# A change to a kernel

A Trainium2 kernel in raw Bass. Each change is traced through the code before it is run; then its result is given, and at the end why.

## The inputs

From the reference program:

~~~python
kernel_name = 'mk_gnn_resnorm_d2_gnn_r8_1b3ecb'
~~~

The reference program's inputs, by name, type and shape:

~~~text
x: float32 [6250, 256]
src: int32 [200000]
dst: int32 [200000]
edge_weight: float32 [200000]
node_vec: float32 [6250]
L0_gnn_gat_w: float32 [256, 256]
L0_gnn_gat_a_src: float32 [4, 64]
L0_gnn_gat_a_tgt: float32 [4, 64]
L0_gnn_gat_b: float32 [256]
L0_gnn_ln_local_g: float32 [256]
L0_gnn_ln_local_b: float32 [256]
L0_gnn_ln_global_g: float32 [256]
L0_gnn_ln_global_b: float32 [256]
L0_gnn_ln2_g: float32 [256]
L0_gnn_ln2_b: float32 [256]
L0_gnn_in_proj_w: float32 [512, 256]
L0_gnn_conv_w: float32 [256, 4]
L0_gnn_conv_b: float32 [256]
L0_gnn_x_proj_w: float32 [48, 256]
L0_gnn_dt_proj_w: float32 [256, 16]
L0_gnn_dt_proj_b: float32 [256]
L0_gnn_A_log: float32 [256, 16]
L0_gnn_D_param: float32 [256]
L0_gnn_out_proj_w: float32 [256, 256]
L0_gnn_wl: float32 [256, 256]
L0_gnn_wg: float32 [256, 256]
L0_gnn_ff1_w: float32 [512, 256]
L0_gnn_ff1_b: float32 [512]
L0_gnn_ff2_w: float32 [256, 512]
L0_gnn_ff2_b: float32 [256]
L1_gnn_W: float32 [256, 256]
L1_gnn_b: float32 [256]
L1_gnn_gamma: float32 [256]
L1_gnn_beta: float32 [256]
~~~

## The kernel

This version passes the check below. Parts that the changes do not touch are left out, as marked.

~~~python
from contextlib import ExitStack
import concourse.bass as bass
from concourse import mybir
F32 = mybir.dt.float32
BF16 = mybir.dt.bfloat16
I32 = mybir.dt.int32
ALU = mybir.AluOpType
ACT = mybir.ActivationFunctionType
AX = mybir.AxisListType
N, E, D = 6250, 200000, 256
HEADS, HD = 4, 64
# ... lines 12 to 19 stand in the diff
DSTATE, DCONV, DTR = 16, 4, 16
CH = 500
CT = CH // TP
NCH = -(-N // CH)
HI, LO = 98, 64
NHIST = HI * LO
SPLITS = 3
EPS = 1e-5
NEG = -3.0e38
class Link:
# ... lines 30 to 35 left out
    def note(self, ins):
        self.n += 1
        ins.then_inc(self.sem, 1)
    def need(self):
        self.eng.wait_ge(self.sem, self.n)
# ... lines 41 to 43 left out
class Parts:
    def __init__(self, nc, stack, prefix):
        self.nc, self.stack, self.prefix, self.sems = nc, stack, prefix, []
    def sb(self, name, shape, dt=F32):
        return self.stack.enter_context(self.nc.sbuf_tensor(self.prefix + name, shape, dt))
    def ps(self, name, shape, dt=F32):
        return self.stack.enter_context(self.nc.psum_tensor(self.prefix + name, shape, dt))
# ... lines 51 to 56 left out
def rsqrt(v, link, out, value, half, square):
    MAGIC, STEPS = float(0x5F3759DF), 3
    link(v.tensor_scalar(out.bitcast(I32), value.bitcast(I32), 1, None, ALU.logical_shift_right))
    v.tensor_scalar(half, value, -0.5, None, ALU.mult)
    link(v.tensor_scalar(out.bitcast(I32), out.bitcast(I32), -1.0, MAGIC, ALU.mult, ALU.add))
# ... lines 62 to 65 left out
def tables_block(nc, A, S, K):
    G = 5
    GN = G * TP
    HC = 16
    HSTEPS = E // TP // HC
    with ExitStack() as stack:
        M = Parts(nc, stack, "tab_")
        gatw = M.sb("gatw", [128, 2, D])
        ablk = M.sb("ablk", [128, 2, 2 * HEADS])
        waug = M.sb("waug", [128, 2, D + 2 * HEADS])
        xt = M.sb("xt", [128, 2, 2, GN])
        rows = M.sb("rows", [TP, 2, G, D + 2 * HEADS])
        split = M.sb("split", [TP, 2, G, SPLITS, HEADS], BF16)
# ... lines 79 to 85 stand in the diff
        spanrow = M.sb("spanrow", [1, NSB])
        widest = M.sb("widest", [1, 1])
        reach = M.sb("reach", [1, 132])
        nrounds = M.sb("nrounds", [1, 1])
        srcs = M.sb("srcs", [TP, E // TP], I32)
        hi = M.sb("hi", [TP, E // TP], I32)
        lo = M.sb("lo", [TP, E // TP], I32)
        hi_b = M.sb("hi_b", [TP, E // TP], BF16)
        lo_b = M.sb("lo_b", [TP, E // TP], BF16)
# ... lines 95 to 98 left out
        pad = M.sb("pad", [NA - N, SPLITS * HEADS], BF16)
        psw = M.ps("psw", [128, 2, 2 * HEADS])
        psr = [M.ps(f"psr{j}", [TP, D + 2 * HEADS]) for j in range(G)]
        psh = M.ps("psh", [HI, LO])
        const_in, weights_in, dst_in, src_in = (M.sem(n) for n in ("const_in", "weights_in", "dst_in", "src_in"))
# ... lines 104 to 108 left out
        smax_ready, smax_out, smax_in = M.sem("smax_ready"), M.sem("smax_out"), M.sem("smax_in")
# ... lines 110 to 112 left out
        PAIRS = TILES // G // 2
        with nc.Block() as block:
            @block.sync
            def _(sp):
                for t, a in ((K.ident, A.ident), (K.iota, A.iota), (K.pidx, A.pidx), (K.steps, A.steps)):
                    sp.dma_start(t[:, :], a).then_inc(const_in, 16)
                sp.dma_start(gatw[:, :, :], A.gat_w.rearrange("(k p) n -> p k n", p=128)).then_inc(weights_in, 16)
# ... lines 120 to 126 stand in the diff
                for par in range(2):
                    sp.dma_start(xt[:, par], xT[:, :, par * GN:(par + 1) * GN]).then_inc(xt_in[par], 16)
                def step(i, last):
                    for par in range(2):
                        sp.wait_ge(proj_copied, i * (2 * G) + (par + 1) * G)
                        sp.dma_start(rows_dram[bass.ds(i * 2 + par, 1)].rearrange("a p j c -> (a p) j c"),
                                     rows[:, par, :, 0:ROW]).then_inc(rows_out[par], 16)
                        sp.wait_ge(rows_maxed, i * 2 + par + 1)
                        sp.dma_start(scores_dram[bass.ds(i * 2 + par, 1)].rearrange("a p j c -> (a p) j c"),
                                     split[:, par].rearrange("p j s h -> p j (s h)")).then_inc(scores_out[par], 16)
                        if not last:
                            sp.dma_start(xt[:, par], xT[:, :, bass.ds((i * 2 + par + 2) * GN, GN)]).then_inc(xt_in[par], 16)
                with sp.Fori(0, PAIRS - 1) as i:
                    step(i, False)
                step(PAIRS - 1, True)
                sp.wait_ge(pad_ready, 1)
                sp.dma_start(S.stgt[N:NA, :], pad[:, :]).then_inc(pad_out, 16)
                sp.wait_ge(pad_out, 16)
# ... lines 145 to 151 stand in the diff
                sp.wait_ge(span_out, 32)
                sp.dma_start(K.low[:, :], S.low.partition_broadcast(128)).then_inc(base_in, 16)
                sp.dma_start(spanrow[:, :], S.span.rearrange("(a n) -> a n", a=1)).then_inc(span_in, 16)
                sp.wait_ge(hist_ready, 1)
# ... lines 156 to 197 left out
            def _(act):
# ... lines 199 to 201 left out
                def step(i, first):
                    for par in range(2):
# ... lines 204 to 207 left out
                        for j in range(G):
                            act.wait_ge(proj_done, i * (2 * G) + par * G + j + 1)
                            act.copy(rows[:, par, j], psr[j][:, :]).then_inc(proj_copied, 1)
# ... lines 211 to 216 left out
            def _(v):
                link = Link(v, link_v)
                v.wait_ge(const_in, 64)
                v.wait_ge(dst_in, 16)
                v.tensor_reduce(lowhigh[:, 0], dst2[:, :, :], axis=AX.X, op=ALU.min)
                link(v.tensor_reduce(lowhigh[:, 1], dst2[:, :, :], axis=AX.X, op=ALU.max))
                v.tensor_tensor(span[:, :], lowhigh[:, 1], lowhigh[:, 0], ALU.subtract).then_inc(span_ready, 1)
# ... lines 224 to 230 left out
                def row_max(i, first):
                    link.restart()
                    for par in range(2):
# ... lines 234 to 242 left out
                        v.tensor_tensor(smax5[:, :, :], smax5[:, :, :], rows[:, par, :, D:D + HEADS], ALU.max).then_inc(rows_maxed, 1)
# ... lines 244 to 250 left out
                def hist_step(i, par, first):
                    if not first:
                        v.wait_ge(oh_used, i * 2 + par - 1)
                    cols = bass.ds((i * 2 + par) * HC, HC)
# ... lines 255 to 262 left out
                v.wait_ge(smax_in, 16)
# ... lines 264 to 270 left out
def ranks_block(nc, A, S, K):
    LOADS = 5
    LT = TILES // LOADS
    with ExitStack() as stack:
        M = Parts(nc, stack, "rank_")
# ... lines 276 to 279 left out
        with nc.Block() as block:
            @block.sync
            def _(sp):
                for i in range(LOADS):
                    sp.dma_start(xrows[:, i * LT:(i + 1) * LT, :],
                                 A.x[i * LT * TP:(i + 1) * LT * TP].rearrange("(t p) c -> p t c", p=TP)).then_inc(x_in[i], 16)
            @block.gpsimd
            def _(pool):
# ... lines 288 to 293 left out
                pool.wait_ge(scattered, 16 * TILES)
# ... lines 295 to 300 left out
def mamba_block(nc, A, S, K):
# ... lines 302 to 309 left out
    with ExitStack() as stack:
        M = Parts(nc, stack, "mam_")
# ... lines 312 to 324 left out
        xT = M.sb("xT", [128, 2, 2, CH])
# ... lines 326 to 383 left out
        with nc.Block() as block:
            @block.sync
            def _(sp):
                sp.dma_start(S.den, K.den[:, :]).then_inc(den_out, 16)
# ... lines 388 to 394 left out
                sp.dma_start(dt_w[:, :], A.dt_wT).then_inc(params_in, 16)
# ... lines 396 to 412 left out
                sp.dma_start(K.den[:, :], S.den).then_inc(den_back, 16)
# ... lines 414 to 527 left out
            def _(act):
# ... lines 529 to 533 left out
                def turn(i, u, on, width):
                    a, b, c, e = (i - lag for lag in range(4))
                    link.restart()
                    def copy_rows():
                        w = width(PROJECT)
                        act.wait_ge(x_turned, a + 1)
                        act.copy(xT[:, u, :, 0:w], psA[:, :, 0:w]).then_inc(xT_ready, 1)
# ... lines 541 to 657 left out
            def _(v):
# ... lines 659 to 669 left out
                def turn(i, u, on, width):
                    a, b, c, e = (i - lag for lag in range(4))
                    link.restart()
                    def rest1():
                        w = width(GATES)
                        v.wait_ge(part1_ready, b + 1)
                        v.tensor_tensor(rest[64:128, 0:w], psA[64:128, 0, 0:w], parts[64:128, 1 - u, 0:w], ALU.subtract).then_inc(rest1_ready, 1)
                    def rest2():
                        w = width(GATES)
                        v.wait_ge(part2_ready, b + 1)
                        v.tensor_tensor(rest[96:128, 0:w], rest[96:128, 0:w], parts[96:128, 1 - u, 0:w], ALU.subtract).then_inc(rest2_ready, 1)
# ... lines 681 to 714 left out
                    for n in range(DSTATE):
# ... lines 716 to 736 left out
                        if on(SCAN):
# ... lines 738 to 742 left out
                            v.tensor_tensor(hc[:, n % 2, :, 0:w], h[n % 2][:, :, 0:w], psC[:, 0:w].unsqueeze(1).to_broadcast([128, 2, w]), ALU.mult
                                            ).then_inc(hc_ready, 1)
                turns(v, turn)
        M.close()
def edge_pass(nc, A, S, K, weighted):
    CREDIT = 4
# ... lines 749 to 755 stand in the diff
    with ExitStack() as stack:
# ... lines 757 to 767 stand in the diff
        if weighted:
# ... lines 769 to 786 stand in the diff
            keycol = M.sb("keycol", [TP, TILES])
            keys = M.sb("keys", [TP, N])
# ... lines 789 to 795 stand in the diff
        tscore_in = [M.sem(f"tscore_in{i}") for i in range(2)]
        rows_in = [M.sem(f"rows_in{i}") for i in range(4)]
        base_ready, sel_ready, b_done, scored, w_ready, weighed = (
            M.sem(n) for n in ("base_ready", "sel_ready", "b_done", "scored", "w_ready", "weighed"))
# ... lines 800 to 804 left out
        rows_used = weighed if weighted else summed
        def in_rounds(eng, before, step, after):
            turns = eng.value_load(K.rounds[0:1, 0:1], min_val=1, max_val=-(-N // W))
            with eng.Fori(0, turns) as r:
                before(r)
                for u in range(4):
                    step(r * QUADS, 0, u)
                with eng.Fori(1, QUADS - 1) as q:
                    for u in range(4):
                        step(r * QUADS + q, q, u)
                for u in range(4):
                    step(r * QUADS + QUADS - 1, QUADS - 1, u)
# ... lines 817 to 822 left out
        with nc.Block() as block:
            @block.sync
            def _(sp):
# ... lines 826 to 828 left out
                def step(m, q, u):
                    s = q * 4 + u
                    n = m * 4 + u
                    hold(sp, summed, DONE(n - 4))
                    sp.dma_start(src[:, u], A.src_cols[bass.ds(s, 1)].rearrange("a p k -> (a p) k")).then_inc(src_in[u], 16)
                    sp.dma_start(dst[:, u], A.dst_cols[bass.ds(s, 1)].rearrange("a p k -> (a p) k")).then_inc(dst_in[u], 16)
# ... lines 835 to 841 stand in the diff
                if weighted:
                    sp.wait_ge(emax_ready, 1)
                    sp.dma_start(S.emax.rearrange("(p a) -> p a", a=1), emax1[:, :]).then_inc(emax_out, 16)
                    sp.wait_ge(emax_out, 16)
                    sp.dma_start(emaxall[:, :], S.emax.partition_broadcast(TP)).then_inc(emax_in, 16)
            @block.gpsimd
            def _(pool):
                pool.wait_ge(credited, 1)
                def step(m, q, u):
# ... lines 851 to 853 left out
                    for k in range(KB):
                        pool.indirect_dma_start(rows[:, u, k, :], None, table,
                                                bass.IndirectOffsetOnAxis(ap=src[:, u, k:k + 1], axis=0)).then_inc(rows_in[u], 16)
                in_rounds(pool, nothing, step, nothing)
            @block.tensor
            def _(pe):
                if weighted:
                    pe.wait_ge(key_ready, 1)
                    nc.tensor.transpose(psT[0][0:TP, 0:TILES], keyrow[:, :],
                                        K.ident[0:TILES, 0:TILES]).then_inc(col_done, 1)
                    pe.wait_ge(col_copied, 1)
                pe.wait_ge(credited, 1)
                def target_scores(m, u):
                    n = m * 4 + u
                    pe.wait_ge(sel_ready, n + 1)
# ... lines 869 to 875 stand in the diff
                    if weighted:
                        target_scores(r * QUADS, 0)
                def step(m, q, u):
                    s = q * 4 + u
                    n = m * 4 + u
                    if weighted and not (isinstance(s, int) and s == NSB - 1):
                        target_scores(m + (u + 1) // 4, (u + 1) % 4)
                    if weighted:
                        pe.wait_ge(weighed, DONE(n))
                    else:
                        pe.wait_ge(sel_ready, n + 1)
                        pe.wait_ge(rows_in[u], (m + 1) * 16 * KB)
                    pe.wait_ge(copied, DONE(n - 2))
                    for k in range(KB):
                        right = wrows[:, u % 2, k] if weighted else rows[:, u, k]
                        last = nc.tensor.matmul(psA[u % 2][:, 0:cols], sel[:, u, k], right, start=(k == 0), stop=(k == KB - 1))
# ... lines 892 to 894 left out
                    for half in range(2):
                        last = nc.tensor.transpose(psT[u % 2][:, half * W:(half + 1) * W], part[:, u % 2, half * 128:(half + 1) * 128],
                                                   K.ident[0:W, 0:W])
                    if weighted:
                        last = nc.tensor.transpose(psT[u % 2][0:HEADS + 1, 2 * W:3 * W], part[:, u % 2, D:], K.ident[0:W, 0:W])
# ... lines 900 to 902 left out
            def _(act):
                if weighted:
                    act.dma_start(degrow[:, :], S.deg[0:N].rearrange("(t p) -> t p", p=TP)).then_inc(key_parts_in, 16)
                    act.dma_start(noise[:, :], A.node_vec.rearrange("(t p) -> t p", p=TP)).then_inc(key_parts_in, 16)
                    act.dma_start(tri[:, :], A.tri).then_inc(key_parts_in, 16)
# ... lines 908 to 910 left out
                    act.copy(keycol[:, :], psT[0][0:TP, 0:TILES]).then_inc(col_copied, 1)
                    act.wait_ge(key_out, 16)
                act.wait_ge(credited, 1)
                def before(r):
                    if weighted:
                        hold(act, base_ready, r + 1)
                        act.dma_start(keys[:, :], S.key.partition_broadcast(TP)).then_inc(keys_in, 16)
                def copy_sums(n, u):
                    act.wait_ge(summed, DONE(n))
                    act.wait_ge(turned, DONE(n - 2))
                    act.copy(part[:, u % 2], psA[u % 2][:, 0:cols]).then_inc(copied, 1)
                def step(m, q, u):
                    n = m * 4 + u
                    if weighted:
                        act.wait_ge(scored, DONE(n))
                        act.wait_ge(summed, DONE(n - 2))
                        act.activation(wrows[:, u % 2, :, D:ROW], expo[:, u % 2], ACT.Exp).then_inc(w_ready, 1)
                    if not (isinstance(q, int) and q == 0 and u == 0):
                        copy_sums(n - 1, (u - 1) % 4)
                def after(r):
                    copy_sums((r + 1) * NSB - 1, 3)
                in_rounds(act, before, step, after)
            @block.vector
            def _(v):
                link = Link(v, link_v)
                for sem in (summed, b_done, copied, turned, added, scored, w_ready, weighed):
                    v.sem_inc(sem, CREDIT)
                link(v.tensor_copy(base[:, :], K.low[:, :]))
                link(v.tensor_copy(base_i[:, :], base[0:1, :]))
                v.sem_inc(base_ready, 1)
                v.sem_inc(credited, 1)
                if weighted:
                    v.wait_ge(key_parts_in, 48)
                    v.tensor_tensor(keyrow[:, :], degrow[:, :], noise[:, :], ALU.add).then_inc(key_ready, 1)
                    v.memset(wrows[:, :, :, ROW:], 1.0)
                    v.memset(emax[:, :, :], NEG)
                    v.memset(K.den[:, :], 0.0)
                    link(v.memset(K.sums[:, :, :], 0.0))
                    v.wait_ge(col_copied, 1)
                def rank_piece(t, u):
                    a, b = PIECES[u]
                    key = keycol[:, bass.ds(t, 1)]
                    link.note(v.tensor_scalar(seen[:, 0:b - a], keys[:, a:b], key, 0.0, ALU.is_lt, ALU.add,
                                              accum_out=K.smaller[:, bass.ds(t * 4 + u, 1)]))
                    if u == 3:
                        own = keys[:, bass.ds(t * TP, TP)]
                        v.tensor_scalar(lowered[:, 0], own, 2.0 ** -24, None, ALU.mult)
                        link.note(v.tensor_scalar(lowered[:, 1], own, 0.0, -1e-30, ALU.is_equal, ALU.mult))
                        link.need()
                        link(v.scalar_tensor_tensor(seen[:, 0:TP], own, key, tri[:, :], ALU.is_equal, ALU.mult,
                                                    accum_out=K.ties[:, bass.ds(t, 1)]))
                        link(v.scalar_tensor_tensor(lowered[:, 0], own, -2.0 ** -24, lowered[:, 0], ALU.mult, ALU.min))
                        link(v.tensor_tensor(own, own, lowered[:, 0], ALU.add))
                        link(v.tensor_tensor(own, own, lowered[:, 1], ALU.add))
                def select(m, s, u, stage):
                    n = m * 4 + u
# ... lines 967 to 981 stand in the diff
                            out = v.tensor_scalar(selT[:, u % 2], dstrow[:, u % 2], base[0:W, bass.ds(s, 1)], K.pidx[0:W, 0:1],
                                                  ALU.subtract, ALU.is_equal)
                        out.then_inc(sel_ready, 1)
                def scores(m, s, u, stage):
                    n = m * 4 + u
                    b = tsum[:, :, :]
                    if stage == 0:
# ... lines 989 to 995 stand in the diff
                        v.scalar_tensor_tensor(bound[:, :, :], bound[:, :, :], 0.2, bound[:, :, :], ALU.mult, ALU.max)
                        link.note(v.scalar_tensor_tensor(score[:, :, :], score[:, :, :], 0.2, score[:, :, :], ALU.mult, ALU.max))
# ... lines 998 to 1004 stand in the diff
                    return v.value_load(base_i[0:1, bass.ds(s, 1)], min_val=0, max_val=N)
                def add_sums(m, u, at):
                    n = m * 4 + u
                    hold(v, turned, DONE(n))
                    hold(v, added, DONE(n - 1))
                    there = K.sums[:, :, bass.ds(at, W)]
                    if weighted:
                        v.tensor_tensor(K.den[:, bass.ds(at, W)], K.den[:, bass.ds(at, W)], psT[u % 2][0:HEADS + 1, 2 * W:3 * W], ALU.add)
                    v.tensor_tensor(there, there, psT[u % 2][:, 0:2 * W].rearrange("p (k w) -> p k w", k=2), ALU.add).then_inc(added, 1)
                def weigh(m, s, u):
# ... lines 1015 to 1021 stand in the diff
                        for stage in range(4):
                            select(r * QUADS, u, u, stage)
                            link.need()
                    if weighted:
                        hold(v, keys_in, (r + 1) * 16)
                def step(m, q, u):
# ... lines 1028 to 1031 left out
                    for stage in range(5):
                        if weighted:
                            scores(m, s, u, stage)
                        if not (known and s >= NSB - 2):
                            select(m + (u + 2) // 4, s + 2, (u + 2) % 4, stage)
                        if weighted or stage == 0:
                            link.need()
                    if weighted:
                        weigh(m, s, u)
                    at = None if known and s == 0 else window(s - 1)
                    if weighted:
                        rank_piece(q, u)
                    if at is not None:
                        add_sums(m - (1 if u == 0 else 0), (u - 1) % 4, at)
                    if known and s == NSB - 1:
# ... lines 1047 to 1052 stand in the diff
                if weighted:
                    link.restart()
                    v.tensor_reduce(emax1[:, :], emax[:, :, :], axis=AX.XY, op=ALU.max).then_inc(emax_ready, 1)
                    v.wait_ge(emax_in, 16)
                    link(v.tensor_reduce(K.emax[:, :], emaxall[:, :], axis=AX.X, op=ALU.max))
        M.close()
def nodes_block(nc, A, S, K):
    G = 2
# ... lines 1061 to 1064 left out
    assert TURNS % 4 == 0
    with ExitStack() as stack:
        M = Parts(nc, stack, "node_")
# ... lines 1068 to 1074 left out
        tsc = M.sb("tsc", [TP, 2, G, SPLITS, HEADS], BF16)
        rank = M.sb("rank", [TP, 2, G], I32)
# ... lines 1077 to 1079 left out
        den = M.sb("den", [TP, G, HEADS])
# ... lines 1081 to 1133 left out
        with nc.Block() as block:
            @block.sync
            def _(sp):
                for t, a in ((wgate[:, 0:2], A.wlT), (wgate[:, 2:4], A.wgT), (ff1[:, :, :], A.ff1_wT), (ff2[:, :, :], A.ff2_wT)):
                    sp.dma_start(t, a.rearrange("(k p) n -> p k n", p=128)).then_inc(weights_in, 16)
                sp.dma_start(ff1_b[:, :], A.ff1_b).then_inc(weights_in, 16)
                sp.dma_start(vecs[:, :, :], A.rowvecs.partition_broadcast(TP)).then_inc(weights_in, 16)
                def load(g, u):
                    sp.dma_start(x[:, u], by_group(A.x, g)).then_inc(x_in[u], 16)
                    sp.dma_start(tsc[:, u % 2].rearrange("p j s h -> p j (s h)"), by_group(S.stgt[0:N], g)).then_inc(tsc_in[u % 2], 16)
                load(0, 0)
                def turn(i, u, on):
# ... lines 1146 to 1151 left out
                    if on(FEED):
# ... lines 1153 to 1156 left out
                        with nc.allow_non_contiguous_dma(reason="one value a node"):
                            sp.dma_start(by_group(S.dinv.rearrange("(n c) -> n c", c=1), g),
                                         dinv[:, (u - FEED) % 4].unsqueeze(2)).then_inc(stored[(u - FEED) % 2], 16)
# ... lines 1160 to 1163 left out
            def _(pool):
                def turn(i, u, on):
                    if on(ENTER):
                        if later(i, 2):
                            hold(pool, rows_used, i - 1)
                        pool.tensor_copy(rank[:, u % 2], K.rank[:, bass.ds(i * G, G)]).then_inc(rank_ready, 1)
                        hold(pool, rank_ready, i + 1)
                        for j in range(G):
                            pool.indirect_dma_start(ym[:, u % 2, j, :], None, S.ys,
                                                    bass.IndirectOffsetOnAxis(ap=rank[:, u % 2, j:j + 1], axis=0)).then_inc(ym_in[u % 2], 16)
# ... lines 1174 to 1234 left out
            def _(act):
                halves = lambda t: t.rearrange("p (k n) -> p k n", k=2)
                act.wait_ge(weights_in, 96)
                def slices(g, first):
# ... lines 1239 to 1241 left out
                    act.copy(denT[:, :], K.den[:, bass.ds(g * GN, GN)]).then_inc(slices_ready, 1)
                slices(0, True)
                def turn(i, u, on):
                    if on(LEAVE):
                        g = i - LEAVE
                        hold(act, x1_turned, g + 1)
                        act.copy(K.sums[:, :, bass.ds(g * GN, GN)], halves(psT[:, 1, 0:2 * GN])).then_inc(x1_copied, 1)
# ... lines 1249 to 1254 left out
                    if on(ENTER):
                        act.wait_ge(bound_ready, i + 1)
                        act.activation(eps_e[:, :, :], den[:, :, :], ACT.Exp, scale=-1.0, bias=K.emax[:, 0:1]).then_inc(eps_ready, 1)
# ... lines 1258 to 1279 left out
            def _(v):
                link = Link(v, link_v)
                v.wait_ge(weights_in, 96)
                def vec(n):
                    return vecs[:, n].unsqueeze(1).to_broadcast([TP, G, D])
                def moments(at, t):
# ... lines 1286 to 1291 left out
                    link.note(v.tensor_scalar(var[:, at], mv[:, at, :, 1], EPS, None, ALU.add))
                def roots(first, end):
                    link.need()
                    rsqrt(v, link, rstd[:, first:end], var[:, first:end], half[:, first:end], square[:, first:end])
                def centre(at, out, t):
                    for j in range(G):
                        last = v.tensor_scalar(out[:, j], t[:, j], mv[:, at, j, 0:1], rstd[:, at, j:j + 1], ALU.subtract, ALU.mult)
                    link.note(last)
                def turn(i, u, on):
# ... lines 1301 to 1303 left out
                    xg, hag, hlg = x[:, u], ha[:, slot], hl[:, slot]
                    if on(ENTER):
                        hold(v, x_in[u], (i - u + 4) * 4)
                        hold(v, tsc_in[slot], (i - slot + 2) * 8)
# ... lines 1308 to 1314 stand in the diff
                        moments(GLOBAL, hag)
                    if on(FEED):
                        g = i - FEED
                        link(v.tensor_tensor(f[:, :, :], h[:, feed], vec(FF2_B), ALU.add))
# ... lines 1319 to 1322 left out
                    if on(ENTER):
                        hold(v, rows_turned, i + 1)
                        hold(v, eps_ready, i + 1)
                        link.note(v.tensor_scalar(var[:, DEGREE], psR[:, :, D + HEADS], 1.0, None, ALU.add))
                        v.scalar_tensor_tensor(den[:, :, :], eps_e[:, :, :], 1e-16, psR[:, :, D:D + HEADS], ALU.mult, ALU.add)
# ... lines 1328 to 1336 left out
                    if on(ENTER):
                        link.note(v.tensor_scalar(den[:, :, :], den[:, :, :], 1e-37, None, ALU.max))
                        link.need()
                        link.note(v.reciprocal(den[:, :, :], den[:, :, :]))
                        v.tensor_tensor(hag, hag, vec(LG_G), ALU.mult)
                        link.need()
                        v.tensor_tensor(pre[:, :, :].rearrange("p j (h f) -> p j h f", h=HEADS),
                                        psR[:, :, 0:D].rearrange("p j (h f) -> p j h f", h=HEADS),
                                        den[:, :, :].unsqueeze(3).to_broadcast([TP, G, HEADS, HD]), ALU.mult).then_inc(rows_used, 1)
                    if on(FEED):
                        link.need()
                        link.note(v.tensor_tensor(f[:, :, :], f[:, :, :], vec(L2_G), ALU.mult))
                    if on(ENTER):
                        hold(v, rows_used, i + 1)
                        link.note(v.tensor_tensor(pre[:, :, :], pre[:, :, :], xg, ALU.add))
# ... lines 1352 to 1392 left out
def output_block(nc, A, S, K, out):
# ... lines 1394 to 1399 left out
    with ExitStack() as stack:
        M = Parts(nc, stack, "out_")
# ... lines 1402 to 1434 left out
        with nc.Block() as block:
            @block.sync
            def _(sp):
                sp.dma_start(w[:, :, :], A.gcn_w.rearrange("(k p) n -> p k n", p=128)).then_inc(weights_in, 16)
                sp.dma_start(vec[:, :, :], A.colvecs).then_inc(weights_in, 16)
                sp.dma_start(dinv[:, :], S.dinv.partition_broadcast(128)).then_inc(dinv_in, 16)
# ... lines 1441 to 1502 left out
            def _(v):
# ... lines 1504 to 1510 left out
                def scale(c, slot):
                    v.wait_ge(o_done, c + 1)
                    v.tensor_tensor(o[:, :, bass.ds(c * CN, CN)], psO[:, slot, :, 0:CN],
                                    dinv[:, bass.ds(c * CN, CN)].unsqueeze(1).to_broadcast([128, 2, CN]), ALU.mult).then_inc(scaled, 1)
# ... lines 1515 to 1525 left out
                v.tensor_tensor(shift[:, :], vec[:, 2], shift[:, :], ALU.subtract).then_inc(norm_ready, 1)
                link.restart()
                def last_norm(q, slot):
# ... lines 1529 to 1532 left out
                    for n in range(GC):
                        c = q * GC + n
                        rows = y[:, slot, 2 * n:2 * n + 2]
                        v.wait_ge(turned, c + 1)
                        v.tensor_tensor(rows, x1[:, slot, 2 * n:2 * n + 2], psT[:, (slot + n) % 2], ALU.add).then_inc(added, 1)
# ... lines 1538 to 1546 left out
                    for t in range(GT):
                        last = v.tensor_scalar(y[:, slot, t], y[:, slot, t], mv1[:, t, 0:1], rstd1[:, t:t + 1], ALU.subtract, ALU.mult)
# ... lines 1549 to 1556 left out
def build(nc, A, out):
    S, K = Named(), Named()
    S.proj = nc.dram_tensor("proj_rows", (N, ROW), F32).ap()
    S.stgt = nc.dram_tensor("target_scores", (NA, SPLITS * HEADS), BF16).ap()
    S.smax = nc.dram_tensor("source_maxima", (TP * HEADS,), F32).ap()
    S.low = nc.dram_tensor("window_lows", (NSB,), F32).ap()
    S.span = nc.dram_tensor("superblock_widths", (NSB,), F32).ap()
    S.deg = nc.dram_tensor("out_degrees", (NHIST,), F32).ap()
    S.key = nc.dram_tensor("keys", (N,), F32).ap()
    S.rank = nc.dram_tensor("ranks", (N,), I32).ap()
    S.xs = nc.dram_tensor("ordered_rows", (N, D), F32).ap()
    S.ys = nc.dram_tensor("mamba_rows", (N, D), F32).ap()
# ... lines 1569 to 1575 stand in the diff
        K.ident = P.sb("ident", [128, 128])
        K.iota = P.sb("iota", [128, 128])
# ... lines 1578 to 1584 stand in the diff
        K.ties = P.sb("ties", [TP, TILES])
        K.sums = P.sb("sums", [128, 2, NA])
        K.den_room = P.sb("den", [128, NA])
        K.den = K.den_room[0:HEADS + 1]
        K.emax = P.sb("emax", [TP, 1])
        tables_block(nc, A, S, K)
        edge_pass(nc, A, S, K, True)
        ranks_block(nc, A, S, K)
        mamba_block(nc, A, S, K)
        nodes_block(nc, A, S, K)
        edge_pass(nc, A, S, K, False)
        output_block(nc, A, S, K, out)
class Named:
    pass
def layout(inputs):
    import numpy as np
    g = {k: np.asarray(v) for k, v in inputs.items()}
    w = {k.split("_gnn_")[1] if "_gnn_" in k else k: v for k, v in g.items()}
    t = lambda a: np.ascontiguousarray(a.T)
    a_blk = np.zeros((D, 2 * HEADS), w["gat_a_src"].dtype)
# ... lines 1605 to 1615 stand in the diff
        "a_log": halves(w["A_log"]), "d_param": halves(w["D_param"]),
        "wlT": t(w["wl"]), "wgT": t(w["wg"]), "ff1_wT": t(w["ff1_w"]), "ff2_wT": t(w["ff2_w"]),
        "ff1_b": t(w["ff1_b"].reshape(4, 128)),
        "rowvecs": np.stack([w[k] for k in ("gat_b", "ln_local_g", "ln_local_b", "ln_global_g", "ln_global_b",
                                            "ln2_g", "ln2_b", "ff2_b")]),
        "gcn_w": w["W"], "colvecs": np.ascontiguousarray(np.stack([w[k].reshape(2, 128) for k in ("b", "gamma", "beta")]).transpose(2, 0, 1)),
        "ident": np.eye(128, dtype=np.float32),
        "iota": np.tile(np.arange(128, dtype=np.float32), (128, 1)),
        "pidx": np.arange(128, dtype=np.float32)[:, None],
        "steps": (W * np.arange(132, dtype=np.float32))[None],
        "tri": np.tril(np.ones((TP, TP), np.float32), -1),
    }
def kernel(**inputs):
# ... lines 1629 to 1633 left out
    for name, a in arrays.items():
        args.__dict__[name[:-2]] = nc.dram_tensor(name, a.shape, mybir.dt.from_np(a.dtype), kind="ExternalInput").ap()
    out = nc.dram_tensor("out_d", (N, D), F32, kind="ExternalOutput").ap()
# ... lines 1637 to 1639 left out
~~~

## The check

Each version is built for the chip and then run in the instruction-level simulator with its race detector on. The run must end, and the outputs must be finite and agree with the reference within bounds. A version can fail by a data race, a semaphore race, a deadlock, NaN or inf, wrong values, a read of memory that it has not written, or a refusal by the build. The simulator fills memory that was never written with NaN and refuses most reads of bytes that still belong to an earlier tile.

## Change 1, to the kernel above

~~~diff
--- before.py
+++ after.py
@@ -12,8 +12,10 @@
 TP = 125
 TILES = N // TP
 KB = 8
-EDGES_SB = KB * TP
-NSB = E // EDGES_SB
+EP = 128
+EDGES_SB = KB * EP
+NSB = 4 * -(-E // (4 * EDGES_SB))
+NOWHERE = 1 << 20
 W = 48
 NA = N + W + 6
 ROW = D + HEADS
@@ -79,7 +81,7 @@
         rest = M.sb("rest", [TP, G, HEADS])
         smax5 = M.sb("smax5", [TP, G, HEADS])
         smax1 = M.sb("smax1", [TP, HEADS])
-        smaxall = M.sb("smaxall", [TP, TP * HEADS])
+        smaxall = M.sb("smaxall", [EP, TP * HEADS])
         dst2 = M.sb("dst2", [NSB // 2, 2, EDGES_SB], I32)
         lowhigh = M.sb("lowhigh", [NSB // 2, 2, 2])
         span = M.sb("span", [NSB // 2, 2])
@@ -120,7 +122,7 @@
                 sp.dma_start(ablk[:, :, :], A.a_blk.rearrange("(k p) n -> p k n", p=128)).then_inc(weights_in, 16)
                 sp.dma_start(waug[:, :, 0:D], A.gat_wT.rearrange("(k p) n -> p k n", p=128)).then_inc(weights_in, 16)
                 sp.dma_start(srcs[:, :], A.src.rearrange("(p c) -> p c", p=TP)).then_inc(src_in, 16)
-                sp.dma_start(dst2[:, :, :], A.dst.rearrange("(p j e) -> p j e", j=2, e=EDGES_SB)).then_inc(dst_in, 16)
+                sp.dma_start(dst2[:, :, :], A.dst_span.rearrange("(p j e) -> p j e", j=2, e=EDGES_SB)).then_inc(dst_in, 16)
                 xT = A.xT.rearrange("(k p) n -> p k n", p=128)
                 rows_dram = S.proj.rearrange("(g j p) c -> g p j c", j=G, p=TP)
                 scores_dram = S.stgt[0:N, :].rearrange("(g j p) c -> g p j c", j=G, p=TP)
@@ -145,7 +147,7 @@
                 sp.wait_ge(smax_ready, 1)
                 sp.dma_start(S.smax.rearrange("(p h) -> p h", h=HEADS), smax1[:, :]).then_inc(smax_out, 16)
                 sp.wait_ge(smax_out, 16)
-                sp.dma_start(smaxall[:, :], S.smax.partition_broadcast(TP)).then_inc(smax_in, 16)
+                sp.dma_start(smaxall[:, :], S.smax.partition_broadcast(EP)).then_inc(smax_in, 16)
                 sp.wait_ge(span_ready, 1)
                 sp.dma_start(S.low.rearrange("(p j) -> p j", j=2), lowhigh[:, 0]).then_inc(span_out, 16)
                 sp.dma_start(S.span.rearrange("(p j) -> p j", j=2), span[:, :]).then_inc(span_out, 16)
@@ -749,7 +751,7 @@
     DONE = lambda n: n + 1 + CREDIT
     QUADS = NSB // 4
     PIECES = [(0, 1562), (1562, 3124), (3124, 4686), (4686, N)]
-    assert QUADS == TILES
+    assert QUADS == TILES - 1
     table = S.proj if weighted else S.x1d
     width = ROW if weighted else D
     cols = ROW + 1 if weighted else D
@@ -757,11 +759,11 @@
         M = Parts(nc, stack, "gat_" if weighted else "gcn_")
         base = M.sb("base", [128, NSB])
         base_i = M.sb("base_i", [1, NSB], I32)
-        src = M.sb("src", [TP, 4, KB], I32)
-        dst = M.sb("dst", [TP, 4, KB], I32)
-        rows = M.sb("rows", [TP, 4, KB, width])
-        rel = M.sb("rel", [TP, 4, KB])
-        sel = M.sb("sel", [TP, 4, KB, W])
+        src = M.sb("src", [EP, 4, KB], I32)
+        dst = M.sb("dst", [EP, 4, KB], I32)
+        rows = M.sb("rows", [EP, 4, KB, width])
+        rel = M.sb("rel", [EP, 4, KB])
+        sel = M.sb("sel", [EP, 4, KB, W])
         part = M.sb("part", [W, 2, cols])
         psA = [M.ps(f"psA{i}", [W, 512]) for i in range(2)]
         psT = [M.ps(f"psT{i}", [128, 512]) for i in range(2)]
@@ -769,18 +771,18 @@
             dstrow = M.sb("dstrow", [W, 2, EDGES_SB], I32)
             tscore = M.sb("tscore", [W, 2, SPLITS * HEADS], BF16)
             selT = M.sb("selT", [W, 2, EDGES_SB], BF16)
-            tsum = M.sb("tsum", [TP, KB, HEADS])
-            wrows = M.sb("wrows", [TP, 2, KB, cols])
-            below = M.sb("below", [TP, KB])
-            above = M.sb("above", [TP, KB])
-            outside = M.sb("outside", [TP, 4, KB])
-            score = M.sb("score", [TP, KB, HEADS])
-            bound = M.sb("bound", [TP, KB, HEADS])
-            masked = M.sb("masked", [TP, KB, HEADS])
-            expo = M.sb("expo", [TP, 2, KB, HEADS])
-            emax = M.sb("emax", [TP, KB, HEADS])
-            emax1 = M.sb("emax1", [TP, 1])
-            emaxall = M.sb("emaxall", [TP, TP])
+            tsum = M.sb("tsum", [EP, KB, HEADS])
+            wrows = M.sb("wrows", [EP, 2, KB, cols])
+            below = M.sb("below", [EP, KB])
+            above = M.sb("above", [EP, KB])
+            outside = M.sb("outside", [EP, 4, KB])
+            score = M.sb("score", [EP, KB, HEADS])
+            bound = M.sb("bound", [EP, KB, HEADS])
+            masked = M.sb("masked", [EP, KB, HEADS])
+            expo = M.sb("expo", [EP, 2, KB, HEADS])
+            emax = M.sb("emax", [EP, KB, HEADS])
+            emax1 = M.sb("emax1", [EP, 1])
+            emaxall = M.sb("emaxall", [TP, EP])
             degrow = M.sb("degrow", [TILES, TP])
             noise = M.sb("noise", [TILES, TP])
             keyrow = M.sb("keyrow", [TILES, TP])
@@ -789,7 +791,7 @@
             tri = M.sb("tri", [TP, TP])
             seen = M.sb("seen", [TP, PIECES[-1][1] - PIECES[-1][0]], BF16)
             lowered = M.sb("lowered", [TP, 2, TP])
-            psb = [M.ps(f"psb{i}", [TP, KB, SPLITS, HEADS]) for i in range(2)]
+            psb = [M.ps(f"psb{i}", [EP, KB, SPLITS, HEADS]) for i in range(2)]
         src_in = [M.sem(f"src_in{i}") for i in range(4)]
         dst_in = [M.sem(f"dst_in{i}") for i in range(4)]
         dstrow_in = [M.sem(f"dstrow_in{i}") for i in range(2)]
@@ -835,7 +837,7 @@
                     if weighted:
                         hold(sp, b_done, DONE(n - 2))
                         at = sp.value_load(base_i[0:1, bass.ds(s, 1)], min_val=0, max_val=N)
-                        sp.dma_start(dstrow[:, u % 2], A.dst[bass.ds(s * EDGES_SB, EDGES_SB)].partition_broadcast(W)
+                        sp.dma_start(dstrow[:, u % 2], A.dst_sel[bass.ds(s * EDGES_SB, EDGES_SB)].partition_broadcast(W)
                                      ).then_inc(dstrow_in[u % 2], 16)
                         sp.dma_start(tscore[:, u % 2], S.stgt[bass.ds(at, W), :]).then_inc(tscore_in[u % 2], 16)
                 in_rounds(sp, before, step, nothing)
@@ -869,7 +871,7 @@
                     pe.wait_ge(tscore_in[u % 2], (m * 2 + u // 2 + 1) * 16)
                     pe.wait_ge(scored, DONE(n - 2))
                     for k in range(KB):
-                        last = nc.tensor.matmul(psb[u % 2][:, k], selT[:, u % 2, k * TP:(k + 1) * TP],
+                        last = nc.tensor.matmul(psb[u % 2][:, k], selT[:, u % 2, k * EP:(k + 1) * EP],
                                                 tscore[:, u % 2], start=True, stop=True)
                     last.then_inc(b_done, 1)
                 def before(r):
@@ -967,15 +969,15 @@
                     if stage == 0:
                         v.wait_ge(dst_in[u], (m + 1) * 16)
                         v.wait_ge(summed, DONE(n - 4))
-                        link.note(v.tensor_scalar(rel[:, u], dst[:, u], base[0:TP, bass.ds(s, 1)], None, ALU.subtract))
+                        link.note(v.tensor_scalar(rel[:, u], dst[:, u], base[0:EP, bass.ds(s, 1)], None, ALU.subtract))
                     elif stage == 1 and weighted:
                         v.tensor_scalar(below[:, :], rel[:, u], 0.0, NEG / 4, ALU.is_lt, ALU.mult)
                         link.note(v.tensor_scalar(above[:, :], rel[:, u], float(W - 1), NEG / 4, ALU.is_gt, ALU.mult))
                     elif stage == 2 and weighted:
                         link.note(v.tensor_tensor(outside[:, u], below[:, :], above[:, :], ALU.add))
                     elif stage == 3:
-                        out = v.tensor_tensor(sel[:, u], rel[:, u].unsqueeze(2).to_broadcast([TP, KB, W]),
-                                              K.iota[0:TP, 0:W].unsqueeze(1).to_broadcast([TP, KB, W]), ALU.is_equal)
+                        out = v.tensor_tensor(sel[:, u], rel[:, u].unsqueeze(2).to_broadcast([EP, KB, W]),
+                                              K.iota[0:EP, 0:W].unsqueeze(1).to_broadcast([EP, KB, W]), ALU.is_equal)
                         if weighted:
                             v.wait_ge(dstrow_in[u % 2], (m * 2 + u // 2 + 1) * 16)
                             v.wait_ge(b_done, DONE(n - 2))
@@ -989,7 +991,7 @@
                         v.wait_ge(b_done, DONE(n))
                         link.note(v.tensor_reduce(b, psb[u % 2][:, :, :, :].rearrange("p k c h -> p k h c"), axis=AX.X, op=ALU.add))
                     elif stage == 1:
-                        v.tensor_tensor(bound[:, :, :], b, K.smax[:, :].unsqueeze(1).to_broadcast([TP, KB, HEADS]), ALU.add)
+                        v.tensor_tensor(bound[:, :, :], b, K.smax[:, :].unsqueeze(1).to_broadcast([EP, KB, HEADS]), ALU.add)
                         v.wait_ge(rows_in[u], (m + 1) * 16 * KB)
                         link.note(v.tensor_tensor(score[:, :, :], rows[:, u, :, D:ROW], b, ALU.add))
                     elif stage == 2:
@@ -998,7 +1000,7 @@
                     elif stage == 3:
                         v.wait_ge(w_ready, DONE(n - 2))
                         v.tensor_tensor(expo[:, u % 2], score[:, :, :], bound[:, :, :], ALU.subtract).then_inc(scored, 1)
-                        link.note(v.tensor_tensor(masked[:, :, :], score[:, :, :], outside[:, u].unsqueeze(2).to_broadcast([TP, KB, HEADS]), ALU.add))
+                        link.note(v.tensor_tensor(masked[:, :, :], score[:, :, :], outside[:, u].unsqueeze(2).to_broadcast([EP, KB, HEADS]), ALU.add))
                     elif stage == 4:
                         link.note(v.tensor_tensor(emax[:, :, :], emax[:, :, :], masked[:, :, :], ALU.max))
                 def window(s):
@@ -1015,7 +1017,7 @@
                     v.wait_ge(w_ready, DONE(m * 4 + u))
                     v.tensor_tensor(wrows[:, u % 2, :, 0:D].rearrange("p k (h f) -> p k h f", h=HEADS),
                                     rows[:, u, :, 0:D].rearrange("p k (h f) -> p k h f", h=HEADS),
-                                    wrows[:, u % 2, :, D:ROW].unsqueeze(3).to_broadcast([TP, KB, HEADS, HD]), ALU.mult).then_inc(weighed, 1)
+                                    wrows[:, u % 2, :, D:ROW].unsqueeze(3).to_broadcast([EP, KB, HEADS, HD]), ALU.mult).then_inc(weighed, 1)
                 def before(r):
                     link.restart()
                     for u in range(2):
@@ -1047,6 +1049,10 @@
                         add_sums(m, u, window(s))
                 def after(r):
                     link.restart()
+                    if weighted:
+                        for u in range(4):
+                            rank_piece(TILES - 1, u)
+                            link.need()
                     link(v.tensor_scalar(base[:, :], base[:, :], float(W), float(N), ALU.add, ALU.min))
                     v.tensor_copy(base_i[:, :], base[0:1, :]).then_inc(base_ready, 1)
                 in_rounds(v, before, step, after)
@@ -1308,7 +1314,7 @@
                         if later(i, 2):
                             hold(v, g_turned, i - 1)
                         link(v.tensor_reduce(den[:, :, :], tsc[:, slot].rearrange("p j s h -> p j h s"), axis=AX.X, op=ALU.add))
-                        link(v.tensor_tensor(den[:, :, :], den[:, :, :], K.smax[:, :].unsqueeze(1).to_broadcast([TP, G, HEADS]), ALU.add))
+                        link(v.tensor_tensor(den[:, :, :], den[:, :, :], K.smax[0:TP, :].unsqueeze(1).to_broadcast([TP, G, HEADS]), ALU.add))
                         v.scalar_tensor_tensor(den[:, :, :], den[:, :, :], 0.2, den[:, :, :], ALU.mult, ALU.max).then_inc(bound_ready, 1)
                         v.wait_ge(ym_in[slot], (i - slot + 2) * 8 * G)
                         link(v.tensor_tensor(hag, xg, ym[:, slot], ALU.add))
@@ -1569,7 +1575,7 @@
     S.x1 = nc.dram_tensor("x1_rows", (N, D), F32).ap()
     S.x1d = nc.dram_tensor("x1_scaled_rows", (N, D), F32).ap()
     S.dinv = nc.dram_tensor("degree_scales", (N,), F32).ap()
-    S.emax = nc.dram_tensor("score_maxima", (TP,), F32).ap()
+    S.emax = nc.dram_tensor("score_maxima", (EP,), F32).ap()
     S.den = nc.dram_tensor("weight_sums", (HEADS + 1, NA), F32).ap()
     with ExitStack() as stack:
         P = Parts(nc, stack, "")
@@ -1578,7 +1584,7 @@
         K.pidx = P.sb("pidx", [128, 1])
         K.steps = P.sb("steps", [1, 132])
         K.low = P.sb("low", [128, NSB])
-        K.smax = P.sb("smax", [TP, HEADS])
+        K.smax = P.sb("smax", [EP, HEADS])
         K.rounds = P.sb("rounds", [1, 1], I32)
         K.rank = P.sb("rank", [TP, TILES], I32)
         K.smaller = P.sb("smaller", [TP, 4 * TILES])
@@ -1605,11 +1611,15 @@
     for h in range(HEADS):
         a_blk[h * HD:(h + 1) * HD, h] = w["gat_a_src"][h]
         a_blk[h * HD:(h + 1) * HD, HEADS + h] = w["gat_a_tgt"][h]
+    spare = NSB * EDGES_SB - E
+    blocks = lambda a: np.ascontiguousarray(a.reshape(NSB, KB, EP).transpose(0, 2, 1))
+    src_sel = np.concatenate([w["src"], np.zeros(spare, w["src"].dtype)])
+    dst_sel = np.concatenate([w["dst"], np.full(spare, NOWHERE, w["dst"].dtype)])
     halves = lambda a: np.ascontiguousarray(a.reshape(2, 128, -1).transpose(1, 0, 2))
     return {
-        "x": w["x"], "xT": t(w["x"]), "src": w["src"], "dst": w["dst"], "node_vec": w["node_vec"],
-        "src_cols": np.ascontiguousarray(w["src"].reshape(NSB, KB, TP).transpose(0, 2, 1)),
-        "dst_cols": np.ascontiguousarray(w["dst"].reshape(NSB, KB, TP).transpose(0, 2, 1)),
+        "x": w["x"], "xT": t(w["x"]), "src": w["src"], "node_vec": w["node_vec"],
+        "src_cols": blocks(src_sel), "dst_cols": blocks(dst_sel),
+        "dst_sel": dst_sel, "dst_span": np.concatenate([w["dst"], np.full(spare, w["dst"][-1], w["dst"].dtype)]),
         "gat_w": w["gat_w"], "gat_wT": t(w["gat_w"]), "a_blk": a_blk,
         "in_wT": t(w["in_proj_w"]), "x_wT": t(w["x_proj_w"]), "dt_wT": t(w["dt_proj_w"]), "out_wT": t(w["out_proj_w"]),
         "conv_w": halves(w["conv_w"]), "conv_b": halves(w["conv_b"]), "dt_b": halves(w["dt_proj_b"]),
~~~

### Trace

1. Hunks in order.
- Constants: `EP = 128`, `EDGES_SB` 1000 to 1024, `NSB` 200 to 4·ceil(200000/4096) = 196, `NOWHERE = 1048576`.
- Tables: `smaxall` gets 128 partitions; `dst2` becomes [98, 2, 1024], fed from `A.dst_span`; the broadcast of `S.smax` goes to 128 partitions.
- Edge pass: `assert QUADS == TILES - 1`; edge buffers go from 125 to 128 partitions; `emaxall` becomes [125, 128]; `psb` gets 128 partitions; `dstrow` comes from `A.dst_sel`; `selT` is sliced by 128; vector operand shapes follow.
- `after`: four `rank_piece(TILES - 1, u)` calls, each followed by `link.need()`.
- Nodes: `K.smax[0:TP, :]`. Build: `S.emax` of 128, `K.smax` of 128 partitions.
- Layout: padded `src_sel`, `dst_sel`, `dst_span`; `dst` removed.

2. Sizes. 196·1024 = 200704, so `spare` is 704. Blocks 0 to 194 hold 199680 real edges; block 195 holds 320 real edges and 704 padding entries. `QUADS` is 49 and `TILES` is 50, so the assert holds. `reshape(NSB, KB, EP)` needs 196·8·128 = 200704 and has it. The last slice of `A.dst_sel` starts at 195·1024 = 199680 and ends at 200704, which is exactly the end. `A.src_cols[bass.ds(s, 1)]` gives [128, 8], matching `src[:, u]`.

3. Does the superblock table still agree? `dst2` holds 98·2·1024 = 200704 values. `lowhigh[:, 0]` is [98, 2]; `S.low.rearrange("(p j) -> p j", j=2)` on 196 values is [98, 2], so every word of `S.low` and `S.span` is written before its broadcast or load, behind `sp.wait_ge(span_out, 32)`. Padding repeats `w["dst"][-1]`, a value already among the last block's real edges, so it does not widen that block. Keeping NOWHERE out of this array keeps it out of the round count. This closes on the two separate arrays.

4. Does a padded edge leak into a sum? Its `rel` is 1048576 minus a base that `ALU.min` with `float(N)` holds to at most 6250, so `rel` is at least 1042326. The Trainium skill's VectorE page puts exact integer conversion below 2^24, and all these values are below it. `sel` compares with iota 0..47 and is zero in every round. `selT` compares `dstrow - base` with partition indices 0..47, also zero, so `psb` is 0 there. The source index is 0, a valid row of both gather tables, so `rows` is finite. The product with a zero selector adds nothing to sums, denominators or the degree column of ones. Closed for both passes.

5. Could padding upset the maximum or the exponent? `above` is `NEG / 4` = -7.5e37, `below` is 0, and `masked` is finite and very negative, so `emax` ignores it. Unmasked, `expo` is lrelu(score) - lrelu(bound), with tsum 0 and the score of source row 0 against the maximum over sources, hence not positive; Exp does not overflow. Closed.

6. Are partitions 125..127 written before their reads? `src` and `dst` arrive whole by DMA. The indirect DMA fills `rows[:, u, k, :]` on 128 partitions. `rel`, `sel`, `outside`, `score`, `expo` have full-partition writers. `wrows` has `weigh` for 0:D, the Exp for D:ROW and `v.memset(wrows[:, :, :, ROW:], 1.0)` for the rest. `v.memset(emax[:, :, :], NEG)` covers 128. `base` is copied from `K.low`, 128 partitions; `K.iota` has 128 rows, loaded whole.

7. `K.smax` on the new partitions: `smaxall` is filled on 128 by the widened broadcast. The reduction after `v.wait_ge(smax_in, 16)` is in left-out lines that the diff does not alter, so its slices cannot be read. A whole-tensor form grows with both declarations. The nodes read is cut to `K.smax[0:TP, :]` to match `den` [125, ...]. This remains the one unseen writer.

8. Maximum across partitions: `emax1` [128, 1] goes to `S.emax` of 128 words, then `S.emax.partition_broadcast(TP)` into `emaxall` [125, 128] after `emax_out` reaches 16. The reduce into `K.emax` [125, 1] waits for `emax_in`. Shapes and order agree.

9. Matmul operands. Scores: stationary `selT[:, u % 2, k*128:(k+1)*128]` is 48 by 128, moving is 48 by 12, output `psb[:, k]` is 128 by 12. k = 7 ends at 1024, the width of `selT`. `psb` is 8·3·4·4 = 384 bytes a partition, as before. Sums: stationary 128 by 48, moving 128 by 261, output 48 by 261, or 1044 bytes, within a 2 KiB bank as the skill's PSUM page requires. All start at partition 0.

10. Ranking coverage. `rank_piece(q, u)` now runs for q = 0, the loop 1..47, and the peeled 48, so tiles 0 to 48. Tile 49 would be missing, but `after` does it. Bounds: `keycol` column 49 of 50, `K.smaller` columns 196..199 of 200, `K.ties` column 49, and keys 6125..6249 of 6250.

11. Do the four added pieces race? Before them, `rank_piece(48, 3)` ends in `link(v.tensor_tensor(own, own, lowered[:, 1], ALU.add))`, the same helper whose use lets the preceding line's result be read next; its body is left out. Piece (49, 0) notes its write of `seen`, then `link.need()` waits, so pieces 1, 2 and 3 rewrite `seen` only after completion. In piece 3, `link.need()` stands between the two `lowered` writes and the `seen[:, 0:TP]` rewrite. The in-place updates of `own` follow the linked tie count. Closed on `link.need()`.

12. Could the next round's reload of `keys` overtake them? Activation issues it after `hold(act, base_ready, r + 1)`. For round 1 that is value 2, which comes from the `base_i` copy after all four pieces and their waits. The load for round r was awaited by `hold(v, keys_in, (r + 1) * 16)`. No new engine waits on another here, so no cycle: the pieces use only vector-side counts, and the final sums were already added by the last step.

13. Loop ends. The peeled step has s = 48·4 + 3 = 195 = `NSB - 1`, so `target_scores` and the final `add_sums` stop on the right step. `select` stops at s = 194 and 195. Activation's `after` copies block (r + 1)·196 - 1. `turns` is capped at ceil(6250/48) = 131, inside 132 steps. `S.stgt` windows end at most at 6250 + 48 = 6298, below `NA` = 6304.

14. Space: partition counts cost nothing per partition; `dstrow` grows 192 bytes, `selT` 96 and `emaxall` 12, while `base`, `base_i` and `K.low` shrink 16 each. Growth is small. `A.dst` has no remaining use in printed lines; histogram input `A.src` is still returned.

15. Forecast: no fault found. The riskiest new access is tile 49's in-place key update against the next key load, closed by the `base_ready` increment placed after the linked pieces. The remaining doubt is the unseen `K.smax` writer. A pass is expected.

Verdict before the run: it passes the check (chance of passing: 90 in 100).

### Result

The version passed the check. It also gave the right result on a Trainium2 chip.

## Why change 1 passed

A near version failed with a data race:

~~~text
RaceCondition: Single-core race (core 0)
WRITE(gat_seen) without proper synchronization with prior op WRITE(gat_seen) which is DVE instruction #4106, but this WRITE is only synchronized with DVE instructions through #4103.
[cut]
~~~

From that version to this one:

~~~diff
--- before.py
+++ after.py
@@ -1053,4 +1053,5 @@
                         for u in range(4):
                             rank_piece(TILES - 1, u)
+                            link.need()
                     link(v.tensor_scalar(base[:, :], base[:, :], float(W), float(N), ALU.add, ALU.min))
                     v.tensor_copy(base_i[:, :], base[0:1, :]).then_inc(base_ready, 1)
~~~

The riskiest place is the new tail in `after`: four `rank_piece(TILES - 1, u)` calls in a row. Each one writes `seen` through `link.note(v.tensor_scalar(seen[:, 0:b - a], ...))`, and `note` only counts and increments the semaphore; the wait is in `need`. In `step`, a single `rank_piece(q, u)` is issued per step, with the `link.need()` calls of the stage loop between one piece and the next.

In `after` that separation is missing unless it is written out. The added `link.need()` inside the `for u in range(4)` loop makes every piece's write of `seen` complete before the next piece rewrites it.

The near version lacks only this line. Its message reports a WRITE of `gat_seen` not ordered with a prior WRITE, DVE instruction #4106, while synchronization reached only #4103. The pair is likely two neighbouring pieces of that loop, since the line that removes the failure stands there; the message does not name the second instruction.

The deciding rule comes from the message and the code: on VectorE, same-engine order does not by itself order two writes of the same bytes. The Trainium skill's VectorE page agrees for the neighbouring case: its drain does not make a same-engine read after a write safe without a semaphore.

The trace in hindsight. The forecast was right, and step 11 decided it: it closes the `seen` rewrites on `link.need()` between pieces, which is the line the near version lacks. 

Steps 7 and 11 rested partly on left-out lines, the `K.smax` writer and the body of `link(...)`. The result settles both doubts for this run. Step 15 ranked the `keys` reload as riskiest; the near failure shows the `seen` rewrite to be the tighter place.

To carry over. When a helper that ends in a noted but unwaited write is moved from a loop whose other stages wait to back-to-back calls, check that a wait stands between each call's write of the shared scratch buffer and the next.
